# A change to a kernel

A Trainium2 kernel in raw Bass. Each change is traced through the code before it is run; then its result is given, and at the end why.

## The inputs

From the reference program:

~~~python
kernel_name = 'mk_gnn_preln_d2_gnn_r32_6c996a'
~~~

The reference program's inputs, by name, type and shape:

~~~text
x: float32 [50000, 160]
src: int32 [25000]
dst: int32 [25000]
edge_attr_16: float32 [25000, 16]
edge_attr_3: float32 [25000, 3]
edge_attr_4: float32 [25000, 4]
edge_attr_64: float32 [25000, 64]
node_vec1: float32 [50000, 1]
L0_gnn_gamma_s: float32 [64]
L0_gnn_beta_s: float32 [64]
L0_gnn_gamma_v: float32 [32]
L0_gnn_Ws_src: float32 [64, 64]
L0_gnn_Wv_src: float32 [32, 32]
L0_gnn_Ws_dst: float32 [64, 64]
L0_gnn_Wv_dst: float32 [32, 32]
L0_gnn_W_rbf: float32 [16, 224]
L0_gnn_W_alpha: float32 [96, 64]
L0_gnn_alpha_dot: float32 [1, 4, 16]
L0_gnn_Ws_val: float32 [96, 64]
L0_gnn_Wv_val: float32 [128, 32]
L0_gnn_Wg: float32 [64, 32]
L0_gnn_w2_ss: float32 [64]
L0_gnn_w2_sv: float32 [64]
L0_gnn_w2_vs: float32 [32]
L0_gnn_w2_vv0: float32 [32]
L0_gnn_w2_vv1: float32 [32]
L0_gnn_Ws_vlin: float32 [96, 64]
L0_gnn_Wv_vlin: float32 [128, 32]
L0_gnn_Wps: float32 [64, 64]
L0_gnn_Wpv: float32 [32, 32]
L1_gnn_ln1_w0: float32 [64]
L1_gnn_ln1_b0: float32 [64]
L1_gnn_ln1_w1: float32 [32]
L1_gnn_ln2_w0: float32 [64]
L1_gnn_ln2_b0: float32 [64]
L1_gnn_ln2_w1: float32 [32]
L1_gnn_msrc_ws: float32 [64, 64]
L1_gnn_msrc_wv: float32 [32, 32]
L1_gnn_mdst_ws: float32 [64, 64]
L1_gnn_mdst_bs: float32 [64]
L1_gnn_mdst_wv: float32 [32, 32]
L1_gnn_rw1: float32 [64, 64]
L1_gnn_rb1: float32 [64]
L1_gnn_rg1: float32 [64]
L1_gnn_rbe1: float32 [64]
L1_gnn_rw2: float32 [64, 64]
L1_gnn_rb2: float32 [64]
L1_gnn_rg2: float32 [64]
L1_gnn_rbe2: float32 [64]
L1_gnn_rw3: float32 [64, 224]
L1_gnn_roff: float32 [224]
L1_gnn_lin_ws: float32 [96, 128]
L1_gnn_lin_bs: float32 [128]
L1_gnn_lin_wv: float32 [128, 32]
L1_gnn_alpha_dot: float32 [8, 8]
L1_gnn_proj_ws: float32 [64, 64]
L1_gnn_proj_bs: float32 [64]
L1_gnn_proj_wv: float32 [32, 32]
L1_gnn_f1_ws: float32 [64, 192]
L1_gnn_f1_bs: float32 [192]
L1_gnn_f1_wv: float32 [32, 64]
L1_gnn_f2_ws: float32 [128, 64]
L1_gnn_f2_bs: float32 [64]
L1_gnn_f2_wv: float32 [64, 32]
~~~

## The kernel

This version passes the check below. Parts that the changes do not touch are left out, as marked.

~~~python
from contextlib import ExitStack
from itertools import zip_longest
import numpy as np
import concourse.bass as bass
from concourse import mybir
F32 = mybir.dt.float32
I32 = mybir.dt.int32
U32 = mybir.dt.uint32
ALU = mybir.AluOpType
ACT = mybir.ActivationFunctionType
AX_X = mybir.AxisListType.X
P = 128
C0, C1 = 64, 32
CV = 3 * C1
D = C0 + CV
WN = 2 * C0 + 3 * C1
EG = 4
NG = 8
FG = 4
RING = 2
# ... lines 21 to 36 left out
W_ALL = dict(ident=(P, P), low=(P, P))
# ... lines 38 to 46 left out
    def __init__(self, eng, sem, step=0, per_step=0, before=0):
        self.eng, self.sem, self.step, self.per_step, self.before = eng, sem, step, per_step, before
# ... lines 49 to 63 left out
def straight(pieces):
    for _ in pieces:
        pass
# ... lines 67 to 70 left out
def moments(nc, t, stats, n, mean, var, tmp):
# ... lines 72 to 78 left out
    if isinstance(n, int):
        yield
        t.wait(d)
        last = nc.vector.scalar_tensor_tensor(var, tmp[1], 1.0 / n, tmp[2], ALU.mult, ALU.add)
    else:
        yield from link(t, nc.vector.tensor_tensor(tmp[1], tmp[1], n, ALU.mult))
        last = nc.vector.tensor_tensor(var, tmp[1], tmp[2], ALU.add)
    yield from link(t, last)
MOMENTS = 6
def rsqrt(nc, t, y, v, tmp, ready):
    yield from link(t, nc.vector.tensor_scalar(y.bitcast(I32), v.bitcast(I32), -0.5, RSQRT_SEED, ALU.mult, ALU.add))
    for n in range(3):
        yield from link(t, nc.vector.tensor_tensor(tmp, y, y, ALU.mult))
        yield from link(t, nc.vector.scalar_tensor_tensor(tmp, tmp, -0.5, v, ALU.mult, ALU.mult))
        step = nc.vector.scalar_tensor_tensor(y, tmp, 1.5, y, ALU.add, ALU.mult)
# ... lines 94 to 97 left out
def prepare(nc, io, w, flags, T):
    with ExitStack() as ctx:
        sem = lambda n: ctx.enter_context(nc.semaphore(n))
        loaded, vec, pe_done = sem("prep_loaded"), sem("prep_vec"), sem("prep_pe")
        ps = ctx.enter_context(nc.psum_tensor("prep_ps", [P, 3, 512], F32))
# ... lines 103 to 107 left out
        with nc.Block() as block:
# ... lines 109 to 118 left out
            def _(pe):
                pe.wait_ge(loaded, N_IN)
                for n, l in enumerate((a, b)):
                    for k in range(3):
                        last = nc.tensor.matmul(ps[0:1, n, 0:D], l[f"beta{k}"], l[f"in{k}"], start=(k == 0), stop=(k == 2))
                last.then_inc(pe_done, 1)
# ... lines 125 to 128 left out
            def _(dve):
# ... lines 130 to 174 left out
                t.link(v.tensor_scalar(flags["last"][:], dstf[:], dstf[:, T - 1:T], None, ALU.is_equal))
                t.link(v.tensor_tensor(flags["mid"][:], flags["first"][:], flags["last"][:], ALU.max))
                t.link(v.tensor_scalar(flags["mid"][:], flags["mid"][:], -1.0, 1.0, ALU.mult, ALU.add))
                t.link(v.tensor_tensor(end[:], flags["first"][:], flags["last"][:], ALU.mult))
                t.link(v.tensor_tensor(flags["last"][:], flags["last"][:], end[:], ALU.subtract))
# ... lines 180 to 185 left out
def nodes(nc, io, w, N_STEPS):
    with ExitStack() as ctx:
# ... lines 188 to 213 left out
        with nc.Block() as block:
            @block.sync
            def _(sp):
                def load(step, b):
                    sp.dma_start(x[:, b], xs[step]).then_inc(x_in[b], 16)
                def store(step):
                    sp.wait_ge(out_ready, step + 1)
                    sp.dma_start(x1s[step], x1[:]).then_inc(x1_out, 16)
                    sp.wait_ge(gv_ready, step + 1)
                    sp.dma_start(gs[step], g[:]).then_inc(g_out, 16)
                    sp.dma_start(aggs[step], fill[:]).then_inc(fill_out, 16)
                load(0, 0)
                load(1, 1)
                sp.wait_ge(filled, NG)
                with sp.Fori(0, PAIRS - 1) as i:
                    for b in range(2):
                        store(2 * i + b)
                        load(2 * i + b + 2, b)
                store(2 * PAIRS - 2)
                if ODD:
                    load(2 * PAIRS, 0)
                store(2 * PAIRS - 1)
                if ODD:
                    store(2 * PAIRS)
# ... lines 238 to 240 left out
            def act_step(act, step, b):
                act.wait_ge(gv_ready, step)
                act.wait_ge(negm_ready, step + 1)
                for j in range(NG):
                    k = nc.scalar.activation(u[:, j], x[:, b, j], ACT.Relu, bias=negm[:, j:j + 1])
# ... lines 246 to 251 left out
            def dve_step(dve, step, b, half):
# ... lines 253 to 259 left out
                straight(moments(nc, t, stats[:], D, mean[:], var[:], tmps(NG)))
# ... lines 261 to 267 left out
                straight(moments(nc, t, stat2[:, 0], C0, mean2[:], var2[:], tmps(NG)))
                straight(moments(nc, t, stat2[:, 1], CV, mean3[:], var3[:], [tmp[:, i, NG:2 * NG] for i in range(4)]))
# ... lines 270 to 275 left out
                straight(rsqrt(nc, t, flat(r[:]), flat(e[:]), tmp[:, 0], r_ready))
                t.close()
                dve.wait_ge(r_ready, step + 1)
                dve.wait_ge(x1_out, 16 * step)
                for j in range(NG):
                    v.scalar_tensor_tensor(x1[:, j], u[:, j], r[:, 0, j:j + 1], x[:, b, j], ALU.mult, ALU.add)
                dve.wait_ge(g_out, 16 * step)
                for j in range(NG):
                    k = v.tensor_scalar(g[:, j, 0:C0], u[:, j, 0:C0], mean2[:, j:j + 1], r[:, 1, j:j + 1],
                                        ALU.subtract, ALU.mult)
                k.then_inc(out_ready, 1)
            @block.scalar
            def _(act):
                with act.Fori(0, PAIRS) as i:
                    for b in range(2):
                        act_step(act, 2 * i + b, b)
                if ODD:
                    act_step(act, N_STEPS - 1, 0)
            @block.vector
            def _(dve):
                for j in range(NG):
                    nc.vector.tensor_copy(fill[:, j], w["l1"]["fill"]).then_inc(filled, 1)
                with dve.Fori(0, PAIRS) as i:
                    for b in range(2):
                        dve_step(dve, 2 * i + b, b, i)
                if ODD:
                    dve_step(dve, N_STEPS - 1, 0, PAIRS)
class Radial:
    LN = EG + MOMENTS + 1 + RSQRT + 1
    def __init__(self, nc, io, w, ctx, T):
        self.nc, self.io, self.l, self.ident, self.groups = nc, io, w["l1"], w["ident"], T // EG
        sb = lambda n, s: ctx.enter_context(nc.sbuf_tensor("r_" + n, s, F32))
        pb = lambda n, s: ctx.enter_context(nc.psum_tensor("r_" + n, s, F32))
        sem = lambda n: ctx.enter_context(nc.semaphore("r_" + n))
        both = lambda f, n, *a: [f(f"{n}{i}", *a) for i in range(2)]
        self.rad_in = sb("rad_in", [65, EG * P])
# ... lines 312 to 318 stand in the diff
    def copies(self, sp):
        part = lambda m, g: m[:, bass.ds(g * (EG * P), EG * P)]
        def load(g):
            sp.dma_start(self.rad_in[0:64], part(self.io["attr64"], g)).then_inc(self.loaded, 16)
# ... lines 323 to 334 stand in the diff
        if n == 0:
            pe.wait_ge(self.loaded, 16 * g + 16)
        else:
            pe.wait_ge(self.ht_ready[0], g + 1)
        inp, wt = ((self.rad_in, self.l["r1"]), (self.h[0], self.l["r2"]))[n]
# ... lines 340 to 352 stand in the diff
        if n == 0:
# ... lines 354 to 360 stand in the diff
        self.nc.vector.memset(self.rad_in[64:65], 1.0).then_inc(self.ones_ready, 1)
    def layer_norm(self, dve, g, n):
        v, z, mean, var, factor, tmp = self.nc.vector, self.z[n], self.mean[n], self.var[n], self.factor[n], self.tmp[n]
        t = Tick(dve, self.vec[n], g, self.LN)
        wide = lambda a: a[:].unsqueeze(2).to_broadcast([P, EG, 64])
        dve.wait_ge(self.h_ready[n], g + 1)
        for j in range(EG):
            k = t.mark(v.bn_stats(self.stats[n][:, j], self.hz[n][:, j * 64:(j + 1) * 64]))
        yield
        t.wait(k)
        yield from moments(self.nc, t, self.stats[n][:], 64, mean[:], var[:], [tmp[:, i] for i in range(4)])
        c = t.mark(v.tensor_scalar(var[:], var[:], EPS, None, ALU.add))
        dve.wait_ge(self.zt_ready[n], g)
        t.mark(v.tensor_tensor(z[:], self.hz[n][:, 0:EG * 64].rearrange("p (j c) -> p j c", c=64), wide(mean), ALU.subtract))
        t.wait(c)
        yield from rsqrt(self.nc, t, factor[:], var[:], tmp[:, 0], self.r_ready[n])
        t.close()
        yield
        dve.wait_ge(self.r_ready[n], g + 1)
        v.tensor_tensor(z[:], z[:], wide(factor), ALU.mult).then_inc(self.z_ready[n], 1)
def edges(nc, io, w, flags, T, layer, vals, logits):
    H = (4, 8)[layer]
    SW, VW = C0 // H, C1 // H
    STEPS = T // EG
    KINDS = ("CBA", "BA")[layer]
    U = EG * len(KINDS)
    LAST_KIND = KINDS[0]
    K = 2 * EG
    l = w[("l0", "l1")[layer]]
    table = io[("g", "x1")[layer]]
    RADK = (16, 65)[layer]
    mrow = w[f"mrow{layer}"]
    with ExitStack() as ctx:
        name = lambda n: f"e{layer}_{n}"
        sb = lambda n, s, dt=F32: ctx.enter_context(nc.sbuf_tensor(name(n), s, dt))
        pb = lambda n, s: ctx.enter_context(nc.psum_tensor(name(n), s, F32))
# ... lines 397 to 408 left out
        tp = pb("tp", [P, RING, 512])
        mm = pb("mm", [P, RING, 512])
        o1 = pb("o1", [P, RING, 512])
        if layer == 0:
            normed = rows
            o2 = pb("o2", [P, RING, 512])
# ... lines 415 to 441 left out
        def kinds_at(g):
            return "".join(k for k in KINDS if 0 <= g - LAG[k] < STEPS)
        def units_before(g):
            return EG * sum(len(kinds_at(i)) for i in range(g))
        def groups(i, start):
# ... lines 447 to 450 left out
        LOOPED = range(DEPTH - 1, STEPS if layer == 0 else STEPS - 1)
        def run_steps(run, body):
            first = lambda g: kinds_at(g)[0] if kinds_at(g) else None
            for g in range(LOOPED.start):
                body(groups(g, 0), units_before(g), kinds_at(g), True, first(g + 1))
            with run.Fori(0, len(LOOPED)) as i:
                body(groups(i, LOOPED.start), i * U + units_before(LOOPED.start), KINDS, True, KINDS[0])
            for g in range(LOOPED.stop, STEPS + DEPTH - 1):
                body(groups(g, 0), units_before(g), kinds_at(g), False, first(g + 1))
        def units(kinds):
            return [(k, j) for j in range(EG) for k in kinds]
        with nc.Block() as block:
            @block.sync
            def _(sp):
                def load(g):
                    if layer == 0:
                        sp.dma_start(rad_in[:], io["attr16"][:, bass.ds(g * (EG * P), EG * P)]).then_inc(rad_ready, 16)
                    else:
                        sp.dma_start(rad_in[0:64], io["rad"][:, bass.ds(g * (EG * P), EG * P)]).then_inc(rad_ready, 16)
                if layer == 1:
                    sp.dma_start(edge_vec[:], io["attr3"]).then_inc(y_ready, 16)
                load(0)
                with sp.Fori(0, STEPS - 1) as g:
                    sp.wait_ge(mm_ready["A"], EG * g + EG + TWO)
                    load(g + 1)
            @block.gpsimd
            def _(pool):
# ... lines 478 to 481 left out
                with pool.Fori(0, STEPS) as g:
# ... lines 483 to 498 left out
            def _(pe):
# ... lines 500 to 503 left out
                def turn(g, j, kind, n, slot):
                    pe.wait_ge(tp_moved, n + 1)
                    if kind == "A":
                        if layer == 0:
                            pe.wait_ge(gathered[j], 32 * g + 32)
                        else:
                            pe.wait_ge(ns_ready, K * g + 2 * j + 2)
                            pe.wait_ge(nv_ready, K * g + 2 * j + 2)
                        src, cuts = normed[:, 2 * j:2 * j + 2].rearrange("p s c -> p (s c)"), (0, 128, 256, 320)
                    elif kind == "B":
                        pe.wait_ge(prod_ready, EG * g + j + 1 + TWO)
                        src, cuts = prod[:, j], (0, 128, 256, 352)
                    else:
                        pe.wait_ge(val_ready, EG * g + j + 1 + TWO)
                        src, cuts = val[:, j], (0, 128, 224)
                    for c in range(len(cuts) - 1):
                        m = cuts[c + 1] - cuts[c]
                        last = nc.tensor.transpose(tp[0:m, slot, c * P:(c + 1) * P], src[:, cuts[c]:cuts[c + 1]], w["ident"])
                    last.then_inc(tp_ready[kind], 1)
                def multiply(g, j, kind, n):
# ... lines 524 to 526 left out
                    if kind == "A":
# ... lines 528 to 535 left out
                        last = nc.tensor.matmul(o[:, D:D + WN], rad_in[:, j * P:(j + 1) * P], l["rad"], start=True, stop=True)
                    elif kind == "B":
# ... lines 538 to 544 left out
                        last = nc.tensor.matmul(o[:, B0 + CV:B0 + 2 * CV + 2 * C1], T2[0:CV], l["third"], start=False, stop=True,
                                                skip_group_check=True)
                    else:
# ... lines 548 to 550 left out
                        last = nc.tensor.matmul(o[:, 160:416], T1[0:CV], l["out1"], start=True, stop=True)
                    last.then_inc(mm_ready[kind], 1)
                def body(at, base, kinds, norm, ahead):
                    todo = units(kinds)
                    for i, (kind, j) in enumerate(todo):
                        if i + 1 < len(todo):
                            k, jj = todo[i + 1]
                            turn(at[k], jj, k, base + (i + 1), (i + 1) % RING)
                        elif ahead:
                            turn(next_group(at, ahead), 0, ahead, base + len(todo), 0)
                        multiply(at[kind], j, kind, base + i)
                turn(0, 0, "A", 0, 0)
                run_steps(pe, body)
            @block.scalar
            def _(act):
# ... lines 566 to 568 left out
                def move(g, j, kind, n, slot):
                    cols = (2 if kind == "C" else 3) * P
                    act.wait_ge(tp_ready[kind], EG * g + j + 1 + EG)
                    act.wait_ge(mm_ready[kind], EG * g + j + 1)
                    nc.scalar.copy(turned[:, KINDS.index(kind), j % RING, 0:cols], tp[:, slot, 0:cols]).then_inc(tp_moved, 1)
# ... lines 574 to 594 left out
                def relu(g):
                    act.wait_ge(negm_ready, g + 1)
                    act.wait_ge(ns_ready, K * g)
                    for k in range(K):
                        nc.scalar.activation(u[:, k], rows[:, k], ACT.Relu, bias=negm[:, k:k + 1]).then_inc(u_ready, 1)
# ... lines 600 to 605 left out
                def body(at, base, kinds, norm, ahead):
                    todo = units(kinds)
                    for i, (kind, j) in enumerate(todo):
                        if i + 1 < len(todo):
                            k, jj = todo[i + 1]
                            move(at[k], jj, k, base + (i + 1), (i + 1) % RING)
                        elif ahead:
                            move(next_group(at, ahead), 0, ahead, base + len(todo), 0)
# ... lines 614 to 623 left out
                move(0, 0, "A", 0, 0)
                run_steps(act, body)
            @block.vector
            def _(dve):
# ... lines 628 to 637 left out
                else:
# ... lines 639 to 650 left out
                    straight(rsqrt(nc, t, inverse, length, spare, r_ready))
# ... lines 652 to 686 left out
                def tile(t, at, j, kinds, more):
# ... lines 688 to 692 left out
                    both = [x for x in (c, b) if x]
# ... lines 694 to 707 left out
                    for x in both:
# ... lines 709 to 711 left out
                    for x in both:
                        x.plus()
                        more()
                    for x in both:
# ... lines 716 to 725 left out
                    for z in both:
# ... lines 727 to 807 left out
                def norm_at(g):
                    return layer == 1 and g < STEPS - 1
# ... lines 810 to 812 left out
                def body(at, base, kinds, norm, ahead):
# ... lines 814 to 818 left out
                    if not peeled or g > 0:
                        dve.wait_ge(prod_ready, EG * (min(g, STEPS) if peeled else g) + TWO)
# ... lines 821 to 823 left out
                    hi = min(3, STEPS - g + 2) if peeled else 3
# ... lines 825 to 827 left out
                    for j in range(EG):
# ... lines 829 to 832 left out
                        if norm and layer == 1 and (j == 0 or j == EG - 1):
                            straight(pieces)
# ... lines 835 to 847 left out
                if layer == 1:
                    t = Tick(dve, vec, 0, 0, before)
                    straight(row_moments(t, 0))
                    straight(row_factors(t, 0))
                    assert t.n == NORMS
                    row_scalars(0)
                run_steps(dve, body)
def softmax(nc, w, flags, T, layer, logits):
    H = (4, 8)[layer]
    DEN_EPS = (1e-16, 1e-12)[layer]
    with ExitStack() as ctx:
# ... lines 859 to 876 left out
        with nc.Block() as block:
            @block.tensor
            def _(pe):
                for n in range(3):
                    pe.wait_ge(wide_ready, n + 1)
                    src, out = (keys, keys_t) if n == 0 else (wide, turned)
                    for k in range(2 if n == 0 else 2 * H):
                        last = nc.tensor.transpose(out[:, k], src[:, k], w["ident"])
                    last.then_inc(turned_ready, 1)
# ... lines 886 to 891 left out
            def _(dve):
                v = nc.vector
                t = Tick(dve, vec)
                first, last, mid = flags["first"], flags["last"], flags["mid"]
# ... lines 896 to 908 left out
                if layer == 0:
                    t.mark(v.tensor_copy(flags["tt"][:], eq[:, 1, 1]))
                    t.link(v.tensor_tensor(work[:, 0], eq[:, 1, 1], w["low"], ALU.mult))
# ... lines 912 to 925 left out
                def combine():
                    bc = lambda f: f[:].unsqueeze(2).to_broadcast(ths)
                    t.link(v.tensor_tensor(total[:], total[:], bc(mid), ALU.mult))
                    for q, f in enumerate((first, last)):
# ... lines 930 to 946 left out
                t.link(v.tensor_tensor(fwd[:], fwd[:], ends[:].unsqueeze(2).to_broadcast(ths), ALU.mult))
                for h in range(H):
                    t.mark(v.tensor_tensor_scan(total[:, ::-1, h], flags["nxt"][:, ::-1], fwd[:, ::-1, h], 0.0, ALU.mult, ALU.add))
                t.done()
                t.mark(v.tensor_scalar(edge[:, 0], total[:, 0], open_[:], None, ALU.mult))
                t.link(v.tensor_copy(edge[:, 1], total[:, T - 1]))
                across(3, ALU.mult, eq, ALU.add)
                combine()
                t.link(v.tensor_scalar(total[:], total[:], DEN_EPS, None, ALU.add))
                t.link(v.reciprocal(total[:], total[:]))
                t.link(v.tensor_tensor(logits[:], logits[:], total[:], ALU.mult))
def scatter(nc, io, w, flags, T, layer, vals, alpha):
    H = (4, 8)[layer]
    STEPS = T // EG
    l = w[("l0", "l1")[layer]]
    table = io[("x1", "agg")[layer]]
    with ExitStack() as ctx:
        name = lambda n: f"a{layer}_{n}"
        sb = lambda n, s, dt=F32: ctx.enter_context(nc.sbuf_tensor(name(n), s, dt))
        pb = lambda n, s: ctx.enter_context(nc.psum_tensor(name(n), s, F32))
        sem = lambda n: ctx.enter_context(nc.semaphore(name(n)))
        weighted = sb("weighted", [P, EG, D])
        sums = sb("sums", [P, EG, D])
        merged = sb("merged", [P, D])
        same = sb("same", [P, EG])
        index = sb("index", [P, EG], I32)
        turned = sb("turned", [P, RING, 2 * P])
        rows = sb("rows", [P, EG, D])
        tp, out = pb("tp", [P, RING, 512]), pb("out", [P, RING, 512])
        vec, zeroed, sum_ready, tp_ready = sem("vec"), sem("zeroed"), sem("sum_ready"), sem("tp_ready")
        tp_moved, out_ready, row_ready = sem("tp_moved"), sem("out_ready"), sem("row_ready")
        index_ready, pool_gate = sem("index_ready"), sem("pool_gate")
        written = [sem(f"written{j}") for j in range(EG)]
# ... lines 980 to 985 stand in the diff
                def _(sp):
                    net.copies(sp)
            @block.gpsimd
            def _(pool):
                def hold(s, value):
                    pool.wait_ge(s, value)
                    pool.sem_inc(pool_gate, 1)
                bound = pool.to_reg(io["rows"] - 1)
                with pool.Fori(0, STEPS) as g:
                    for j in range(EG):
                        hold(written[j], 16 * g)
                        nc.gpsimd.tensor_copy(index[:, j:j + 1], flags["row"][:, bass.ds(g * EG + j, 1)]).then_inc(index_ready, 1)
                    for j in range(EG):
                        hold(index_ready, EG * g + j + 1)
                        hold(row_ready, EG * g + j + 1 + RING)
                        nc.gpsimd.indirect_dma_start(table, bass.IndirectOffsetOnAxis(ap=index[:, j:j + 1].bitcast(U32), axis=0),
                                                     rows[:, j], None, bounds_check=bound, oob_is_err=False,
                                                     compute_op=ALU.add).then_inc(written[j], 16)
                for j in range(EG):
                    pool.wait_ge(written[j], 16 * STEPS)
                pool.wait_ge(row_ready, tiles + 1 + RING)
                nc.gpsimd.indirect_dma_start(table, bass.IndirectOffsetOnAxis(ap=flags["tail_at"][:].bitcast(U32), axis=0),
                                             rows[:, 0], None, bounds_check=bound, oob_is_err=False,
                                             compute_op=ALU.add).then_inc(tails_written, 16)
                pool.wait_ge(tails_written, 16)
            @block.tensor
            def _(pe):
                pe.sem_inc(tp_ready, EG)
                def turn(i, j, src):
                    pe.wait_ge(tp_moved, i + 1)
                    for c, (a, b) in enumerate(((0, 128), (128, 160))):
                        last = nc.tensor.transpose(tp[0:b - a, j % RING, c * P:(c + 1) * P], src[:, a:b], w["ident"])
                    last.then_inc(tp_ready, 1)
                def turn_sums(g, j):
                    pe.wait_ge(sum_ready, EG * g + j + 1)
                    turn(EG * g + j, j, sums[:, j])
                def project(i, j):
                    pe.wait_ge(tp_moved, i + 1 + RING)
                    pe.wait_ge(row_ready, i + 1)
                    nc.tensor.matmul(out[:, j % RING, 0:D], turned[:, j % RING, 0:P], l["p0"], start=True, stop=False)
# ... lines 1026 to 1055 stand in the diff
                turn(tiles, 0, merged[:])
                project(tiles, 0)
            @block.scalar
            def _(act):
                act.sem_inc(tp_moved, RING)
                act.sem_inc(row_ready, RING)
                def move(i, j):
                    act.wait_ge(tp_ready, i + 1 + EG)
                    nc.scalar.copy(turned[:, j % RING], tp[:, j % RING, 0:2 * P]).then_inc(tp_moved, 1)
                def keep(i, j, uses):
                    act.wait_ge(out_ready, i + 1)
# ... lines 1067 to 1088 stand in the diff
            def _(dve):
                v = nc.vector
                for q in range(RING):
                    v.memset(tp[:, q], 0.0).then_inc(zeroed, 1)
                v.memset(sums[:], 0.0).then_inc(zeroed, 1)
                dve.wait_ge(zeroed, 3)
                def add_up(g, others):
                    t = Tick(dve, vec, g, 2)
                    dve.wait_ge(sum_ready, EG * g)
                    step = bass.ds(g * EG, EG)
                    t.mark(v.tensor_copy(same[:], flags["same"][:, step]))
                    t.mark(v.tensor_tensor(weighted[:].rearrange("p j (h c) -> p j h c", h=H),
                                           vals[:, step, :].rearrange("p j (h c) -> p j h c", h=H),
                                           alpha[:, step, :].unsqueeze(3).to_broadcast([P, EG, H, D // H]), ALU.mult))
                    t.done()
                    t.close()
                    for j in range(EG):
                        if j:
                            dve.wait_ge(sum_ready, EG * g + j)
                        dve.wait_ge(tp_ready, EG * g + j + 1)
                        v.scalar_tensor_tensor(sums[:, j], sums[:, (j - 1) % EG], same[:, j:j + 1], weighted[:, j],
                                               ALU.mult, ALU.add).then_inc(sum_ready, 1)
                        next(others, None)
                    straight(others)
# ... lines 1113 to 1124 stand in the diff
    N2 = 2 * FG
    c = w["ff"]
    FN = FG * P
    with ExitStack() as ctx:
        sb = lambda n, s, dt=F32: ctx.enter_context(nc.sbuf_tensor("f_" + n, s, dt))
        pb = lambda n, s: ctx.enter_context(nc.psum_tensor("f_" + n, s, F32))
        sem = lambda n: ctx.enter_context(nc.semaphore("f_" + n))
        x, agg, a0 = sb("x", [P, 2, N2, D]), sb("agg", [P, 2, N2, D]), sb("a0", [P, 2, N2])
        u, y = sb("u", [P, N2, D]), sb("y", [P, 2, N2, D])
        norm = sb("norm", [P, 2, N2, 161])
        res, a0_kept = sb("res", [P, 2, N2, D]), sb("a0_kept", [P, 2, N2])
        stats, stat2 = sb("stats", [P, N2, 6]), sb("stat2", [P, 2, N2, 6])
        mean, negm, var = sb("mean", [P, N2]), sb("negm", [P, N2]), sb("var", [P, N2])
        share = sb("share", [P, 2 * N2])
        mean2, var2 = sb("mean2", [P, 2, N2]), sb("var2", [P, 2, N2])
        r, r2, tmp = sb("r", [P, N2]), sb("r2", [P, 2, N2]), sb("tmp", [P, 4, 2 * N2])
        sT, vT = sb("sT", [65, 2, FN]), sb("vT", [CV, 2, FN])
        hid, gate = sb("hid", [P, 2, FN]), sb("gate", [P, 2, FN])
        f0, f1 = sb("f0", [P, 2, FN]), sb("f1", [65, 2, FN])
        o = sb("o", [P, 2, FG, D])
        pS, pV = pb("pS", [65, FN]), pb("pV", [CV, FN])
        pH, pG, p0, p1 = pb("pH", [P, FN]), pb("pG", [P, FN]), pb("p0", [P, FN]), pb("p1", [64, FN])
        pO = pb("pO", [P, 2, 512])
        x_in, o_out = [sem("x_in0"), sem("x_in1")], [sem("o_out0"), sem("o_out1")]
        vec, negm_ready, u_ready, r_ready, y_ready = sem("vec"), sem("negm_ready"), sem("u_ready"), sem("r_ready"), sem("y_ready")
        scale_ready, ns_ready, nv_ready, res_ready = sem("scale_ready"), sem("ns_ready"), sem("nv_ready"), sem("res_ready")
        s_turned, v_turned, s_moved, v_moved = sem("s_turned"), sem("v_turned"), sem("s_moved"), sem("v_moved")
        g_mm, hid_mm, fv_mm, hid_ready, gate_ready = sem("g_mm"), sem("hid_mm"), sem("fv_mm"), sem("hid_ready"), sem("gate_ready")
        f_ready, o_mm, o_ready, gate_pe, pool_gate = sem("f_ready"), sem("o_mm"), sem("o_ready"), sem("gate_pe"), sem("pool_gate")
        grp = lambda a: a.rearrange("(g p j) c -> g p j c", p=P, j=N2)
        xs, aggs, outs = grp(io["x1"]), grp(io["agg"]), grp(io["out"])
        a0s = io["a0"].rearrange("(g p j) c -> g p (j c)", p=P, j=N2)
        FRONT = N2 + MOMENTS + 1 + RSQRT + 2 * N2 + (MOMENTS + 1) + 3 + RSQRT + 1
        HALVES = 2 * STEPS
        def known(n, low, high=STEPS):
            return isinstance(n, int) and low <= n < high
        assert STEPS % 2 and STEPS > 4
        def steps(run, step, peeled=0):
            step(0, 0, True, False, False)
            step(1, 1, True, True, False)
            pairs = (STEPS - 3) // 2
            if pairs > peeled:
                with run.Fori(0, pairs - peeled) as i:
                    step(2 * i + 2, 0, True, True, True)
                    step(2 * i + 3, 1, True, True, True)
            for s in range(2 * (pairs - peeled) + 2, STEPS - 1):
                step(s, s % 2, True, True, True)
            step(STEPS - 1, 0, False, True, True)
        with nc.Block() as block:
            @block.sync
            def _(sp):
                def load(s, b):
                    sp.dma_start(x[:, b], xs[s]).then_inc(x_in[b], 16)
                    sp.dma_start(agg[:, b], aggs[s]).then_inc(x_in[b], 16)
                    sp.dma_start(a0[:, b], a0s[s]).then_inc(x_in[b], 16)
                def store(k, step, h, slot):
                    sp.wait_ge(o_ready, FG * (k + 1))
                    sp.dma_start(outs[step][:, h * FG:(h + 1) * FG], o[:, slot]).then_inc(o_out[slot], 16)
                def step(s, b, front, back, more):
                    if not known(s, STEPS - 2):
                        sp.wait_ge(res_ready, s + 1)
                        load(s + 2, b)
                    if more:
                        store(2 * s - 3, s - 2, 1, 1)
                    if back:
                        store(2 * s - 2, s - 1, 0, 0)
                load(0, 0)
                load(1, 1)
                steps(sp, step, 1)
                store(HALVES - 3, STEPS - 2, 1, 1)
                store(HALVES - 2, STEPS - 1, 0, 0)
                store(HALVES - 1, STEPS - 1, 1, 1)
                for slot in range(2):
                    sp.wait_ge(o_out[slot], 16 * STEPS)
# ... lines 1199 to 1203 left out
                def step(s, b, front, back, more):
                    hold(ns_ready, N2 * (s + 1))
                    if back:
                        hold(o_ready, FG * (2 * s - 2))
                    nc.gpsimd.tensor_copy(a0_kept[:, b], a0[:, b])
                    nc.gpsimd.tensor_tensor(res[:, b], x[:, b], y[:, b], ALU.add).then_inc(res_ready, 1)
                steps(pool, step)
            @block.vector
            def _(dve):
# ... lines 1213 to 1272 left out
                def step(s, b, front, back, more):
                    t = Tick(dve, vec, s + 1, FRONT)
                    n, o = s + 1, 1 - b
                    earlier = outputs(2 * s - 3, s - 2, b, 1, s - 2) if more else iter(())
                    later = outputs(2 * s - 2, s - 1, o, 0, s - 1) if back else iter(())
                    if front:
                        among(first_moments(t, n, o, (s + 1) // 2 if known(s, 0) else nth[b]), earlier)
                    straight(earlier)
                    if front:
                        if back:
                            dve.wait_ge(res_ready, s)
                        sums(n, o)
                    if back:
                        gated(2 * s - 1, 1)
                    if front:
                        sum_moments(t, n, o)
                        among(factors(t, n, o), later)
                    straight(later)
                    gated(2 * s, 0)
                    if front:
                        scalars(n, o)
# ... lines 1294 to 1300 left out
                straight(first_moments(t, 0, 0, 0))
                sums(0, 0)
                sum_moments(t, 0, 0)
                straight(factors(t, 0, 0))
# ... lines 1305 to 1308 left out
                with dve.Fori(0, (STEPS - 3) // 2) as i:
# ... lines 1310 to 1312 left out
                step(STEPS - 1, 0, False, True, True)
                straight(outputs(HALVES - 3, STEPS - 2, 1, 1, STEPS - 2))
                gated(HALVES - 1, 1)
                for h in range(2):
                    straight(outputs(HALVES - 2 + h, STEPS - 1, 0, h, STEPS - 1))
            @block.tensor
            def _(pe):
                def turn(k, step, b, h):
                    for part, ready, moved, rows, a, done in ((pS, ns_ready, s_moved, 65, 0, s_turned),
                                                              (pV, nv_ready, v_moved, CV, 65, v_turned)):
                        pe.wait_ge(ready, N2 * step + (h + 1) * FG)
                        pe.sem_inc(gate_pe, 1)
                        pe.wait_ge(moved, k)
                        pe.sem_inc(gate_pe, 1)
                        for j in range(FG):
                            last = nc.tensor.transpose(part[:, j * P:(j + 1) * P], norm[:, b, h * FG + j, a:a + rows], w["ident"])
                        last.then_inc(done, 1)
                def hidden(k, slot):
                    pe.wait_ge(s_moved, k + 1)
                    pe.wait_ge(gate_ready, k)
                    nc.tensor.matmul(pG[:], c["s"][:, 128:256], sT[:, slot], start=True, stop=True).then_inc(g_mm, 1)
                    pe.wait_ge(hid_ready, k)
                    nc.tensor.matmul(pH[:], c["s"][:, 0:128], sT[:, slot], start=True, stop=True).then_inc(hid_mm, 1)
                    pe.wait_ge(v_moved, k + 1)
                    pe.wait_ge(f_ready, k)
                    nc.tensor.matmul(p0[:], c["v0"], vT[:, slot], start=True, stop=True)
                    nc.tensor.matmul(p1[:], c["v1"], vT[:, slot], start=True, stop=True).then_inc(fv_mm, 1)
# ... lines 1340 to 1350 left out
                def step(s, b, front, back, more):
                    if back:
                        hidden(2 * s - 1, 1)
                    turn(2 * s, s, b, 0)
                    if back:
                        output(2 * s - 2, 0)
                    turn(2 * s + 1, s, b, 1)
                    hidden(2 * s, 0)
                    if back:
                        output(2 * s - 1, 1)
                steps(pe, step)
                hidden(HALVES - 1, 1)
# ... lines 1363 to 1365 left out
            def _(act):
                def move(k, slot):
                    act.wait_ge(s_turned, k + 1)
                    nc.scalar.copy(sT[:, slot], pS[:]).then_inc(s_moved, 1)
                    act.wait_ge(v_turned, k + 1)
                    if not known(k, 0, 2):
                        act.wait_ge(fv_mm, k - 1)
                    nc.scalar.copy(vT[:, slot], pV[:]).then_inc(v_moved, 1)
# ... lines 1374 to 1379 left out
                def hidden_of(k, slot):
                    act.wait_ge(hid_mm, k + 1)
                    nc.scalar.activation(hid[:, slot], pH[:], ACT.Silu).then_inc(hid_ready, 1)
                def relu(n, b):
                    act.wait_ge(negm_ready, n + 1)
                    act.wait_ge(y_ready, N2 * n)
                    for j in range(N2):
                        nc.scalar.activation(u[:, j], x[:, b, j], ACT.Relu, bias=negm[:, j:j + 1]).then_inc(u_ready, 1)
# ... lines 1388 to 1394 left out
                def step(s, b, front, back, more):
                    if back:
                        gate_of(2 * s - 1, 1)
                    if front:
                        relu(s + 1, 1 - b)
                    if back:
                        hidden_of(2 * s - 1, 1)
                    move(2 * s, 0)
                    move(2 * s + 1, 1)
                    gate_of(2 * s, 0)
                    hidden_of(2 * s, 0)
                    if front:
                        vectors(s + 1, 1 - b)
# ... lines 1408 to 1412 left out
def build(nc, io, N_ROWS, T):
    with ExitStack() as ctx:
# ... lines 1415 to 1420 left out
        w["ident"], w["low"] = w["all"]["ident"], w["all"]["low"]
        w["mrow0"], w["mrow1"] = sb("message_bias0", [1, D])[:], sb("message_bias1", [1, D])[:]
        flags = {n: sb(n, [P, T + EG], I32) for n in ("src", "dst", "row")}
        flags |= {n: sb(n, [P, T]) for n in ("same", "nxt", "first", "last", "mid")}
# ... lines 1425 to 1483 left out
def kernel(**inputs):
    import concourse.bacc as bacc
    from concourse.bass_utils import run_bass_kernel_spmd as run
# ... lines 1487 to 1490 left out
    T = -(-E // (P * EG)) * EG
# ... lines 1492 to 1546 left out
    w_all = place(W_ALL, {"ident": [(0, 0, np.eye(P, dtype=f32))], "low": [(0, 0, np.tril(np.ones((P, P), f32), -1))]})
# ... lines 1548 to 1559 left out
    io["rad"] = nc.dram_tensor("table_rad", (64, E_ROWS), F32).ap()
    io["out"] = nc.dram_tensor("out", (N_ROWS, D), F32, kind="ExternalOutput").ap()
    build(nc, io, N_ROWS, T)
    got = run(nc, [{f"in_{k}": m for k, m in arrays.items()}], core_ids=[0]).results[0]["out"]
    return got[:N]
~~~

## The check

Each version is built for the chip and then run in the instruction-level simulator with its race detector on. The run must end, and the outputs must be finite and agree with the reference within bounds. A version can fail by a data race, a semaphore race, a deadlock, NaN or inf, wrong values, a read of memory that it has not written, or a refusal by the build. The simulator fills memory that was never written with NaN and refuses most reads of bytes that still belong to an earlier tile.

## Change 1, to the kernel above

~~~diff
--- before.py
+++ after.py
@@ -312,7 +312,7 @@
         self.h = [sb("h1", [65, EG * P]), sb("h2", [64, EG * P])]
         self.z, self.stats, self.tmp = both(sb, "z", [P, EG, 64]), both(sb, "stats", [P, EG, 6]), both(sb, "tmp", [P, 4, EG])
         self.mean, self.var, self.factor = (both(sb, n, [P, EG]) for n in ("mean", "var", "factor"))
-        self.hz, self.zt = both(pb, "hz", [P, 512]), pb("zt", [64, EG * P])
+        self.hz, self.zt = both(pb, "hz", [P, 512]), both(pb, "zt", [64, EG * P])
         self.loaded, self.stored, self.ones_ready, self.gate_pe = (sem(n) for n in ("loaded", "stored", "ones_ready", "gate_pe"))
         self.vec, self.h_ready, self.r_ready, self.z_ready, self.zt_ready, self.ht_ready = (
             both(sem, n) for n in ("vec", "h_ready", "r_ready", "z_ready", "zt_ready", "ht_ready"))
@@ -323,12 +323,16 @@
         def store(g):
             sp.wait_ge(self.ht_ready[1], g + 1)
             sp.dma_start(part(self.io["rad"], g), self.h[1][:]).then_inc(self.stored, 16)
-        load(0)
-        with sp.Fori(0, self.groups - 1) as i:
-            sp.wait_ge(self.h_ready[0], i + 1)
-            load(i + 1)
+        for g in range(3):
+            if g:
+                sp.wait_ge(self.h_ready[0], g)
+            load(g)
+        with sp.Fori(0, self.groups - 3) as i:
+            sp.wait_ge(self.h_ready[0], i + 3)
+            load(i + 3)
             store(i)
-        store(self.groups - 1)
+        for g in range(self.groups - 3, self.groups):
+            store(g)
         sp.wait_ge(self.stored, 16 * self.groups)
     def hidden(self, pe, g, n):
         pe.wait_ge(self.z_ready[n], g)
@@ -340,13 +344,13 @@
         for j in range(EG):
             last = self.nc.tensor.matmul(self.hz[n][:, j * 64:(j + 1) * 64], inp[:, j * P:(j + 1) * P], wt, start=True, stop=True)
         last.then_inc(self.h_ready[n], 1)
-    def turn(self, pe, g, n, used):
+    def turn(self, pe, g, n):
         pe.wait_ge(self.z_ready[n], g + 1)
         pe.sem_inc(self.gate_pe, 1)
-        pe.wait_ge(self.ht_ready[1 - n], used)
+        pe.wait_ge(self.ht_ready[n], g)
         pe.sem_inc(self.gate_pe, 1)
         for j in range(EG):
-            last = self.nc.tensor.transpose(self.zt[:, j * P:(j + 1) * P], self.z[n][:, j], self.ident)
+            last = self.nc.tensor.transpose(self.zt[n][:, j * P:(j + 1) * P], self.z[n][:, j], self.ident)
         last.then_inc(self.zt_ready[n], 1)
     def gates(self, act, g, n):
         act.wait_ge(self.zt_ready[n], g + 1)
@@ -354,7 +358,7 @@
             act.wait_ge(self.h_ready[1], g)
         else:
             act.wait_ge(self.stored, 16 * g)
-        self.nc.scalar.activation(self.h[n][0:64], self.zt[:], ACT.Silu, bias=self.l[f"rbe{n + 1}"],
+        self.nc.scalar.activation(self.h[n][0:64], self.zt[n][:], ACT.Silu, bias=self.l[f"rbe{n + 1}"],
                                   scale=self.l[f"rg{n + 1}"]).then_inc(self.ht_ready[n], 1)
     def ones(self):
         self.nc.vector.memset(self.h[0][64:65], 1.0)
@@ -980,6 +984,12 @@
         tails_ready, merged_ready, tails_written = sem("tails_ready"), sem("merged_ready"), sem("tails_written")
         tiles = EG * STEPS
         net = Radial(nc, io, w, ctx, T) if layer == 0 else None
+        def run_steps(run, step):
+            step(0, 0, True)
+            step(1, 1, True)
+            with run.Fori(2, STEPS - 1) as g:
+                step(g, 2, True)
+            step(STEPS - 1, 2, False)
         with nc.Block() as block:
             if net:
                 @block.sync
@@ -1026,30 +1036,29 @@
                     nc.tensor.matmul(out[:, j % RING, 0:D], turned[0:32, j % RING, P:2 * P], l["p1"],
                                      start=False, stop=True).then_inc(out_ready, 1)
                 pe.wait_ge(zeroed, 3)
+                def step(g, low, high):
+                    if net:
+                        net.turn(pe, g, 0)
+                        if low > 1:
+                            net.turn(pe, g - 2, 1)
+                        if high:
+                            net.hidden(pe, g + 1, 0)
+                        if low > 0:
+                            net.hidden(pe, g - 1, 1)
+                    for j in range(EG):
+                        if j < EG - 1 or high:
+                            turn_sums(g + (j + 1) // EG, (j + 1) % EG)
+                            project(EG * g + j, j)
                 if net:
                     pe.wait_ge(net.ones_ready, 1)
                     net.hidden(pe, 0, 0)
-                    net.turn(pe, 0, 0, 0)
                 turn_sums(0, 0)
-                with pe.Fori(0, STEPS - 1) as g:
-                    if net:
-                        net.hidden(pe, g + 1, 0)
-                        net.hidden(pe, g, 1)
-                    for j in range(EG):
-                        turn_sums(g + (j + 1) // EG, (j + 1) % EG)
-                        project(EG * g + j, j)
-                        if net and j == 2:
-                            net.turn(pe, g + 1, 0, g)
-                    if net:
-                        net.turn(pe, g, 1, g + 2)
+                run_steps(pe, step)
+                project(tiles - 1, EG - 1)
                 if net:
+                    net.turn(pe, STEPS - 2, 1)
                     net.hidden(pe, STEPS - 1, 1)
-                    pe.wait_ge(net.ht_ready[1], STEPS - 1)
-                    net.turn(pe, STEPS - 1, 1, STEPS)
-                for j in range(EG - 1):
-                    turn_sums(STEPS - 1, j + 1)
-                    project(tiles - EG + j, j)
-                project(tiles - 1, EG - 1)
+                    net.turn(pe, STEPS - 1, 1)
                 pe.wait_ge(row_ready, tiles - 1 + RING)
                 nc.tensor.matmul(out[:, 0, 256:256 + D], flags["tt"][:], sums[:, EG - 1], start=True, stop=True).then_inc(tails_ready, 1)
                 pe.wait_ge(merged_ready, 1)
@@ -1067,22 +1076,20 @@
                     act.wait_ge(written[j], 16 * uses)
                     nc.scalar.copy(rows[:, j], out[:, j % RING, 0:D]).then_inc(row_ready, 1)
                 act.wait_ge(zeroed, 3)
+                def step(g, low, high):
+                    if net:
+                        net.gates(act, g, 0)
+                        if low > 1:
+                            net.gates(act, g - 2, 1)
+                    for j in range(EG):
+                        if j < EG - 1 or high:
+                            move(EG * g + j + 1, j + 1)
+                        keep(EG * g + j, j, g)
+                move(0, 0)
+                run_steps(act, step)
                 if net:
-                    net.gates(act, 0, 0)
-                move(0, 0)
-                with act.Fori(0, STEPS - 1) as g:
-                    for j in range(EG):
-                        move(EG * g + j + 1, j + 1)
-                        keep(EG * g + j, j, g)
-                    if net:
-                        net.gates(act, g + 1, 0)
-                        net.gates(act, g, 1)
-                if net:
+                    net.gates(act, STEPS - 2, 1)
                     net.gates(act, STEPS - 1, 1)
-                for j in range(EG):
-                    if j < EG - 1:
-                        move(tiles - EG + j + 1, j + 1)
-                    keep(tiles - EG + j, j, STEPS - 1)
                 move(tiles, 0)
                 keep(tiles, 0, STEPS)
             @block.vector
@@ -1113,12 +1120,19 @@
                 def together(*pieces):
                     for _ in zip_longest(*pieces):
                         yield
+                def step(g, low, high):
+                    norms = []
+                    if net and high:
+                        norms.append(net.layer_norm(dve, g + 1, 0))
+                    if net and low > 0:
+                        norms.append(net.layer_norm(dve, g - 1, 1))
+                    add_up(g, together(*norms))
                 if net:
                     net.ones()
                     straight(net.layer_norm(dve, 0, 0))
-                with dve.Fori(0, STEPS - 1) as g:
-                    add_up(g, together(net.layer_norm(dve, g + 1, 0), net.layer_norm(dve, g, 1)) if net else iter(()))
-                add_up(STEPS - 1, net.layer_norm(dve, STEPS - 1, 1) if net else iter(()))
+                run_steps(dve, step)
+                if net:
+                    straight(net.layer_norm(dve, STEPS - 1, 1))
                 dve.wait_ge(tails_ready, 1)
                 v.tensor_copy(merged[:], out[:, 0, 256:256 + D]).then_inc(merged_ready, 1)
 def feed(nc, io, w, STEPS):
~~~

### Trace

1. The hunks in order.
 - `zt` becomes `both(pb, "zt", [64, EG * P])`, one more PSUM tensor.
 - `copies` peels three loads and three stores; `rad_in`, `loaded`, `h_ready[0]`, `stored`.
 - `turn` loses `used`, waits on `ht_ready[n] >= g`, writes `zt[n]`.
 - `gates` reads `zt[n]`.
 - `run_steps` is new: steps 0 and 1, `Fori(2, STEPS - 1)`, last step.
 - PE, ACT and DVE bodies are rebuilt on it. The second layer's `hidden` and norm run in step g for group g-1, and its `turn` and `gates` in step g for group g-2.
 Write S for `STEPS`.

2. PSUM space. `hz` takes 2 banks, each `zt` is 512 fp32 = 2048 bytes per partition, so 2 banks. `tp` and `out` are `[P, RING, 512]`, 2 banks each. The total is 8 of 8. Does anything longer-lived hold a bank? `edges` at layer 0 holds `tp`, `mm`, `o1`, `o2`, which is already 8, so nothing global can. It fits exactly. The names `r_zt0` and `r_zt1` differ from the semaphores `r_zt_ready0` and `r_zt_ready1`.

3. SP loads. `load(0)`; wait `h_ready[0] >= 1`, `load(1)`; wait >= 2, `load(2)`; in the loop wait i+3, `load(i+3)`. Each load g>0 therefore follows the completion of `hidden(g-1, 0)`, the last reader of `rad_in`. That `hidden` itself waited for `loaded >= 16*g`, so two loads are never in flight on `loaded`. The loop covers loads 3..S-1 and stores 0..S-4; the tail stores S-3..S-1. All groups are covered once.

4. Does SP order block PE? `load(i+3)` comes after `store(i-1)`, which needs `gates(i-1, 1)`, in ACT step i+1, fed by `turn(i-1, 1)` in PE step i+1. The consumer `hidden(i+3, 0)` sits in PE step i+2. The producer is earlier, so no cycle. For i=0 there is no earlier store. `gates(g, 1)` waits `stored >= 16*g`, that is `store(g-1)`, which SP issues after `load(g+2)`; that load needs `hidden(g+1, 0)`, PE step g, before ACT step g+2. Closed.

5. First steps on PE. `hidden(0,0)` needs `ones_ready` and `loaded` 16. DVE's `straight(layer_norm(0, 0))` gives `z_ready[0]` = 1, then step 0 adds up tile 0, which releases `turn_sums(0, 0)`. PE step 0: `turn(0,0)` waits `z_ready[0] >= 1`, `ht_ready[0] >= 0`; `hidden(1,0)` waits `loaded >= 32`. DVE step 0 norm (1,0) waits `h_ready[0] >= 2` and `zt_ready[0] >= 1`, both from PE step 0 before its `turn_sums(0,1)`.
 ACT now puts `move(0, 0)` before `gates(0, 0)`; the move needs only tile 0's transpose, which PE does before step 0. No cycle.

6. Step 1. PE: `turn(1,0)` needs `z_ready[0] >= 2` (DVE step 0 tail) and `ht_ready[0] >= 1` (ACT step 0). `hidden(2,0)` needs `loaded` 48. `hidden(0,1)` needs `ht_ready[0] >= 1`. ACT `gates(1,0)` waits `h_ready[1] >= 1`, from this `hidden(0,1)`. DVE runs norms (2,0) and (0,1). Nothing in PE's step-1 net section waits for ACT's step 1.

7. Middle step g=5. PE: `turn(5,0)` needs `z_ready[0] >= 6` (norm (5,0), DVE step 4) and `ht_ready[0] >= 5` (ACT step 4). `turn(3,1)` needs `z_ready[1] >= 4` (norm (3,1), DVE step 4) and `ht_ready[1] >= 3` (`gates(2,1)`, ACT step 4). `hidden(6,0)` needs `z_ready[0] >= 6`. `hidden(4,1)` needs `z_ready[1] >= 4` and `ht_ready[0] >= 5`. ACT: `gates(5,0)` needs `zt_ready[0] >= 6`, `h_ready[1] >= 5`; `gates(3,1)` needs `zt_ready[1] >= 4`. DVE norms (6,0), (4,1) need `h_ready[0] >= 7`, `h_ready[1] >= 5`, `zt_ready[0] >= 6`, `zt_ready[1] >= 4`. All come from PE step 5's start.

8. Can the scatter tiles close a cycle with that? PE step 4 ends with `turn_sums(5, 0)`, needing `sum_ready >= 21`, DVE step 5 at j=0. In `add_up` that instruction precedes the first `next(others)`, and it waits only for `tp_ready >= 21`. PE gave 4 at the start, so 17 transposes, tiles 0..16, done in PE step 3. DVE step 5 at j=0 therefore does not need PE step 5. `project(19)` waits `tp_moved >= 22`, moves 0..19, from ACT steps up to 4. No cycle.

9. Buffer reuse, with the old shared waits gone. Is `zt[n]` overwritten while ACT reads it? `turn(g, n)` waits `ht_ready[n] >= g`, raised by `gates(g-1, n)`. The two layers no longer share a bank, so the removed `ht_ready[1 - n]` wait is not needed; engines colliding in one bank are what the Trainium skill's PSUM page warns of, and here the banks differ.
 `h[0]`: `gates(g,0)` waits `h_ready[1] >= g`, so `hidden(g-1,1)` has read it; `hidden(g,1)` waits `ht_ready[0] >= g+1`, so it reads group g, not g+1, since `gates(g+1,0)` waits for it.
 `h[1]`: `gates(g,1)` waits `stored >= 16*g`. `z[n]`: the subtract waits `zt_ready[n] >= g`. `hz[n]`: `hidden` waits `z_ready[n] >= g`. All per-group orders hold whatever the lag.

10. Last step g=S-1, `high` False. PE: `turn(S-1,0)`, `turn(S-3,1)`, `hidden(S-2,1)`, tiles j=0..2, then `project(tiles-1, 3)`, whose transpose came at j=2. Then `turn(S-2,1)` needs `z_ready[1] >= S-1` (DVE last step) and `ht_ready[1] >= S-2` (ACT last step). `hidden(S-1,1)` needs `ht_ready[0] >= S`: `gates(S-1,0)`, whose `h_ready[1] >= S-1` is met. DVE's trailing norm (S-1,1) needs `h_ready[1] >= S` and `zt_ready[1] >= S-1`, both given. `turn(S-1,1)` needs `ht_ready[1] >= S-1`: ACT's trailing `gates(S-2,1)`, after `stored >= 16*(S-2)` from `store(S-3)`. The chain ends.

11. Counts. First-layer groups: hidden 0, then 1..S-1; turns and gates 0..S-1; norms 0..S-1. Second layer: hidden 0..S-2 plus S-1; turns and gates 0..S-3 plus two; norms 0..S-2 plus S-1. `Tick` for each `vec[n]` gets consecutive g. ACT moves 0, 1..tiles-1, keeps 0..tiles-1, then the tail pair. For layer 1 `norms` is empty and `zip_longest()` yields nothing.
 The `out[:, 0, 256:...]` matmul still waits `row_ready >= tiles - 1 + RING`, so `keep(tiles-2)` has left bank 0.

12. Operands and loops. `zt[n][:]` as an ACT source is `[64, 512]` fp32 in PSUM, legal as before. A nonzero `Fori` start appears only here, with expressions such as `g - 2`; similar subtractions (`k - 1`, `s - 2`) exist in passing code. A small S would upset `Fori(0, groups - 3)`, but S comes from left-out lines.

13. Forecast: no fault found. The riskiest new access is the transpose into `zt[1]` for g-2 beside layer 0's traffic, closed by `pe.wait_ge(self.ht_ready[n], g)` and its own bank. Remaining doubt is the exact 8-bank fit and the loop start. The version should pass.

Verdict before the run: it passes the check (chance of passing: 90 in 100).

### Result

The version passed the check.

## Why change 1 passed

A near version deadlocked:

~~~text
DeadlockException: Deadlock detected!
simulate(): machine quiescent with 31 timeline(s) still parked — deadlock:
  core 0 I-2640: parked on SemWait { wait: SyncWait { sync_type: semaphore, id: 153, ant_name: Some("a0_row_ready"), wait_mode: sem_ge_reg, wait_value: None, wait_reg: Some("Pool_tmp_2631") }, receive_overhead_ns: 8 }
  core 0 I-2743: parked on SemWait { wait: SyncWait { sync_type: semaphore, id: 163, ant_name: Some("r_loaded"), wait_mode: sem_ge_imm, wait_value: Some(48), wait_reg: None }, receive_overhead_ns: 29 }
[cut]
~~~

From that version to this one:

~~~diff
--- before.py
+++ after.py
@@ -324,10 +324,14 @@
             sp.wait_ge(self.ht_ready[1], g + 1)
             sp.dma_start(part(self.io["rad"], g), self.h[1][:]).then_inc(self.stored, 16)
-        load(0)
-        with sp.Fori(0, self.groups - 1) as i:
-            sp.wait_ge(self.h_ready[0], i + 1)
-            load(i + 1)
+        for g in range(3):
+            if g:
+                sp.wait_ge(self.h_ready[0], g)
+            load(g)
+        with sp.Fori(0, self.groups - 3) as i:
+            sp.wait_ge(self.h_ready[0], i + 3)
+            load(i + 3)
             store(i)
-        store(self.groups - 1)
+        for g in range(self.groups - 3, self.groups):
+            store(g)
         sp.wait_ge(self.stored, 16 * self.groups)
     def hidden(self, pe, g, n):
@@ -1045,5 +1049,4 @@
                         if j < EG - 1 or high:
                             turn_sums(g + (j + 1) // EG, (j + 1) % EG)
-                        if j < EG - 1 or high:
                             project(EG * g + j, j)
                 if net:
@@ -1052,9 +1055,9 @@
                 turn_sums(0, 0)
                 run_steps(pe, step)
+                project(tiles - 1, EG - 1)
                 if net:
                     net.turn(pe, STEPS - 2, 1)
                     net.hidden(pe, STEPS - 1, 1)
                     net.turn(pe, STEPS - 1, 1)
-                project(tiles - 1, EG - 1)
                 pe.wait_ge(row_ready, tiles - 1 + RING)
                 nc.tensor.matmul(out[:, 0, 256:256 + D], flags["tt"][:], sums[:, EG - 1], start=True, stop=True).then_inc(tails_ready, 1)
~~~

The riskiest place is the SP queue, which waits for stores between the loads PE needs. Code rule: with layer 1 turned and gated two groups late, `load(g)` must not sit behind a store that needs the PE step following its consumer.

In the near version `load(2)` follows `store(0)`. That store waits `ht_ready[1] >= 1`, raised by `gates(0, 1)` in ACT step 2, which needs `turn(0, 1)` in PE step 2. PE stops in step 1 at `hidden(2, 0)`, `pe.wait_ge(self.loaded, 16 * g + 16)`, which is 48. The message shows exactly that: `r_loaded`, wait_value 48. The Pool wait on `a0_row_ready` likely follows from the stalled tiles.

Here `for g in range(3)` issues three loads before any store, and `load(i + 3)` follows only `store(i - 1)`, which needs PE step i+1, while `hidden(i + 3, 0)` is in step i+2.

The tail order is a second guard. `project(tiles - 1, EG - 1)` now precedes `net.turn(pe, STEPS - 1, 1)`. In the old order that turn needs `gates(STEPS - 2, 1)`, which ACT issues after `keep` of tile `tiles - 1`, itself waiting for that project: a cycle by the code, not run, since the first deadlock comes earlier.

On a chip. No chip run of this version is shown, and a pass in the simulator leaves that open.

The trace in hindsight. The forecast was right. Step 4 decided it: it places `load(i+3)` after `store(i-1)` and compares PE steps i+1 and i+2. Step 10 lists `project(tiles-1, 3)` before the trailing turns but does not say that ACT's last `keep` needs it before `gates(S-2,1)`; that order is what closes the tail. The pass settles two doubts: the 8-bank PSUM fit and the `Fori` that starts at 2. Step 12 leaves the value of S to left-out lines, and step 2's claim that nothing global holds a bank leans on the partly printed `edges`.

To carry over. When a pipeline stage is delayed by one more step, recheck every in-order queue that carries both its stores and the loads feeding earlier stages, and recheck the order of the peeled tail against the other engine's tail.
